# A change to a kernel

A Trainium2 kernel in Tile for eight cores. Each change is traced through the code before it is run; then its result is given, and at the end why.

## The inputs

From the reference program:

~~~python
kernel_name = 'mk_seq_postln_d1_jaxref_r4_9c2f24'
_drawn_inputs = setup_float32
def setup_float32(seed: int=0):
    np.random.seed(seed)
    _w = jnp.asarray
    def _L0_attn_setup():
        import jax, jax.numpy as jnp
        import numpy as np
        D_MODEL = 256
        NUM_HEADS = 16
        BATCH = 2
        SEQ = 512
        def _trunc_normal(key, shape, std):
            return jax.random.truncated_normal(key, -3.0, 3.0, shape, dtype=jnp.float32) * std
        key = jax.random.key(0)
        kx, kq, kk, kv, ko = jax.random.split(key, 5)
        std = (2.0 / (D_MODEL + D_MODEL)) ** 0.5
        return {'X': jax.random.normal(kx, (BATCH, SEQ, D_MODEL), dtype=jnp.float32), 'q_proj': _trunc_normal(kq, (D_MODEL, D_MODEL), std), 'k_proj': _trunc_normal(kk, (D_MODEL, D_MODEL), std), 'v_proj': _trunc_normal(kv, (D_MODEL, D_MODEL), std), 'o_proj': _trunc_normal(ko, (D_MODEL, D_MODEL), std)}
    _L0_attn_in = _L0_attn_setup()
    def _L0_ffn_setup():
        import jax, jax.numpy as jnp
        import numpy as np
        NUM_HEADS = 16
        TOP_K = 2
        key = jax.random.key(0)
        ks = jax.random.split(key, 5)
        B, S, D, E = (4, 512, 256, 8)
        scale = 0.02
        return {'x': jax.random.normal(ks[0], (B, S, D), dtype=jnp.float32), 'W_qkv': jax.random.normal(ks[1], (D, 3 * D), dtype=jnp.float32) * scale, 'b_qkv': jnp.zeros((3 * D,), dtype=jnp.float32), 'W_gate': jax.random.normal(ks[2], (D, E), dtype=jnp.float32) * scale, 'b_gate': jnp.zeros((E,), dtype=jnp.float32), 'W_experts': jax.random.normal(ks[3], (E, D, D), dtype=jnp.float32) * scale, 'b_experts': jnp.zeros((E, D), dtype=jnp.float32)}
    _L0_ffn_in = _L0_ffn_setup()
    _d = {'L0_attn_X': _L0_attn_in['X'], 'L0_attn_q_proj': _L0_attn_in['q_proj'], 'L0_attn_k_proj': _L0_attn_in['k_proj'], 'L0_attn_v_proj': _L0_attn_in['v_proj'], 'L0_attn_o_proj': _L0_attn_in['o_proj'], 'L0_ffn_W_qkv': _L0_ffn_in['W_qkv'], 'L0_ffn_b_qkv': _L0_ffn_in['b_qkv'], 'L0_ffn_W_gate': _L0_ffn_in['W_gate'], 'L0_ffn_b_gate': _L0_ffn_in['b_gate'], 'L0_ffn_W_experts': _L0_ffn_in['W_experts'], 'L0_ffn_b_experts': _L0_ffn_in['b_experts']}
    _x0 = _d['L0_attn_X']
    _d['L0_attn_X'] = jax.random.normal(jax.random.fold_in(jax.random.key(0), 1), (4, 2048, 256), dtype=_x0.dtype)
    del _x0
    return _d
def setup_float32(seed=0):
    import zlib
    import numpy as np
    out = dict(_drawn_inputs(seed))
    spreads = {'L0_ffn_b_qkv': (0.0, 0.1), 'L0_ffn_b_gate': (0.0, 0.1), 'L0_ffn_b_experts': (0.0, 0.33)}
    factors = {'L0_ffn_W_qkv': 4.558}
    for name, (base, spread) in spreads.items():
        noise = np.random.default_rng([zlib.crc32(name.encode()), seed]).standard_normal(out[name].shape)
        drawn = base * np.exp(spread * noise) if base else spread * noise
        out[name] = jnp.asarray(drawn.astype(out[name].dtype))
    for name, factor in factors.items():
        out[name] = (out[name] * factor).astype(out[name].dtype)
    return out
def setup_inputs():
    return {k: jnp.asarray(v).astype(jnp.bfloat16) for k, v in setup_float32(0).items()}
~~~

## The kernel

This version passes the check below. Parts that the changes do not touch are left out, as marked.

~~~python
import numpy as np
import concourse.bass as bass
from concourse import mybir
from concourse.kernels.custom_comms.subchip_allgather import tile_subchip_allgather
BF = mybir.dt.bfloat16
F32 = mybir.dt.float32
U32 = mybir.dt.uint32
AF = mybir.ActivationFunctionType
ALU = mybir.AluOpType
AX = mybir.AxisListType
PSUM = bass.MemoryType.PSUM
NPBF = mybir.dt.np(BF)
BIG = 30000.0
EPS = 1e-5
SCALE = 0.25
ONES2 = 0x3F803F80
LAG = 2
SLOT = 1815
def input_shard_spec():
    return {"L0_attn_X": (("core_a", "core_b"), None, None)}
class Lane:
    def __init__(self):
        self.q = []
    def add(self, cols, dve, name, fn, due=1e6):
        self.q.append((cols, dve, name, fn, due))
    def due(self):
        return min(x[4] - 0.75 * i for i, x in enumerate(self.q))
class Stream:
    def __init__(self, nc, ps, pp, lanes, done):
        self.nc, self.ps, self.pp, self.lanes, self.done = nc, ps, pp, lanes, done
        self.slot, self.pend, self.free, self.credit = 0, [], 0.0, 0.0
    def step(self, lane, at):
        cols, dve, name, fn, _ = lane.q.pop(0)
        fn()
        self.done.add(name)
        pe = cols * 0.833 + (107 if cols else 0)
        self.credit -= pe
        self.free = max(self.free, at) + pe + dve + 250
    def need(self, name):
        if name is None or name in self.done:
            return
        lane = next(l for l in self.lanes if any(x[2] == name for x in l.q))
        while name not in self.done:
            self.step(lane, self.slot * SLOT)
    def bg(self, off):
        at = self.slot * SLOT + off
        if self.free > at + 150 or self.credit < 250:
            return
        ready = [lane for lane in self.lanes if lane.q]
        if ready:
            self.step(min(ready, key=Lane.due), at)
    def run(self, u):
        if self.slot % 10 == 0: print("SLOT", self.slot, [len(l.q) for l in self.lanes])
        nc = self.nc
        for n in u["need"]:
            self.need(n)
        s = [self.ps.tile([128, 1024], F32, name="s", tag="s") for _ in range(2)]
        p = self.pp.tile([128, 2048], BF, name="p", tag="p")
        u["qk"](s)
        w = u["width"]
        for i in range(2):
            if w == 512:
                nc.scalar.activation(p[:, i * 1024:(i + 1) * 1024], s[i][:], AF.Exp, scale=SCALE)
            else:
                nc.scalar.activation(p[:, i * 1024:(i + 1) * 1024].rearrange("p (b c) -> p b c", b=2)[:, :, 0:w],
                                     s[i][:].rearrange("p (b c) -> p b c", b=2)[:, :, 0:w], AF.Exp, scale=SCALE)
        u["mask"](p)
        self.credit = min(max(self.credit, -300) + 740, 900)
        self.free = min(self.free, self.slot * SLOT + 600)
        self.pend.append((self.slot, u, p))
        self.bg(540)
        self.pv(self.slot - LAG)
        self.bg(1610)
        self.slot += 1
    def pv(self, upto, force=False):
        closed = False
        while self.pend and self.pend[0][0] <= upto:
            _, u, p = self.pend[0]
            if u["first"] and closed and not force:
                break
            self.pend.pop(0)
            for n in u["vneed"]:
                self.need(n)
            u["pv"](p)
            if u["done"]:
                u["done"]()
                closed = True
    def finish(self):
        print("LEFT", [(len(l.q), l.q[:1]) for l in self.lanes])
        for l in self.lanes:
            while l.q:
                self.step(l, self.slot * SLOT)
        while self.pend:
            self.pv(self.slot, True)
def kernel(tc, ins, outs):
    nc = tc.nc
    X = ins["L0_attn_X"]
# ... lines 98 to 114 left out
    c_qaug = nc.inline_tensor(qaug_d.astype(NPBF), name="c_qaug")
    c_aug = nc.inline_tensor(np.concatenate([ak, kind[:, 0:512]], 1).astype(NPBF), name="c_aug")
    c_qind = nc.inline_tensor(qind.astype(NPBF), name="c_qind")
    c_iota = nc.inline_tensor(np.tile(np.arange(8.0), (128, 1)).astype(np.float32), name="c_iota")
    ag_in = [nc.dram_tensor(f"ag_in{i}", [128, 4096], BF) for i in range(2)]
    ag_out = [nc.dram_tensor(f"ag_out{i}", [2, 128, 4096], BF) for i in range(2)]
    urgent, prep, own, fill = Lane(), Lane(), Lane(), Lane()
    done = set()
    with (
        tc.tile_pool(name="c", bufs=1) as cp,
        tc.tile_pool(name="p", bufs=LAG + 2) as pp,
        tc.tile_pool(name="w", bufs=2) as wp,
        tc.tile_pool(name="s", bufs=3, space=PSUM) as ps,
        tc.tile_pool(name="a", bufs=1, space=PSUM) as pa,
        tc.tile_pool(name="m", bufs=1, space=PSUM) as pm,
        tc.manual_schedule(),
    ):
        stream = Stream(nc, ps, pp, [urgent, prep, own, fill], done)
        def const(shape, dt, name, tag=None):
            return cp.tile(shape, dt, name=name, tag=tag or name)
        def bank(dt=F32, n=512, name="m"):
            return pm.tile([128, n], dt, name=name, tag="m")
        idb = const([128, 128], BF, "idb")
        xs = [const([128, 8, 256], BF, f"xs{t}") for t in range(2)]
# ... lines 139 to 142 left out
        wo = const([128, 2, 256], BF, "wo")
        def wload(eng, t, name):
            eng.dma_start(out=t[:], in_=ins[name].rearrange("(r p) d -> p r d", p=128))
        nc.sync.dma_start(out=idb[:], in_=c_id[:])
        wload(nc.scalar, wk, "L0_attn_k_proj")
        wload(nc.scalar, wq, "L0_attn_q_proj")
        pid = nc.sync.partition_id()
        half = nc.sync.snap(pid % 2)
        who = [half, 1 - half]
        def xload(t, j0):
            nc.sync.dma_start(
                out=xs[t][:, j0:j0 + 4, :],
                in_=xv[bass.ds(who[t], 1), :, j0:j0 + 4, :].rearrange("o p j d -> p (o j) d"))
# ... lines 156 to 178 left out
        iota8 = const([128, 8], F32, "iota8")
# ... lines 180 to 190 left out
        V1 = const([128, 2, 8, 16, 32], BF, "V1")
# ... lines 192 to 195 left out
        def u32(ap):
            return ap.bitcast(U32)
# ... lines 198 to 209 left out
        dummy = wp.tile([128, 8], F32, name="dummy", tag="dummy")
        nc.scalar.activation(dummy[:], warm[:, 0:8], AF.Exp)
        wps = ps.tile([128, 1024], F32, name="wps", tag="s")
        for i in range(5):
            nc.tensor.matmul(wps[:, 0:512], lhsT=warm[:, 0:128], rhs=warm[:], start=True, stop=True)
        def copy(eng, o, i):
            if eng == "v":
                nc.vector.tensor_copy(o, i)
            else:
                nc.scalar.copy(o, i)
        def wtrans(src, dst, padded, eng, s):
            for r in range(2):
                for kt in range(2):
                    nc.tensor.transpose(s[:, (kt * 2 + r) * 128:(kt * 2 + r + 1) * 128],
                                        src[:, r, kt * 128:(kt + 1) * 128], idb[:])
            if padded:
                copy(eng, dst[:].rearrange("p k h c -> p (k h) c")[:, :, 0:16],
                     s[:].rearrange("p (m c) -> p m c", c=16))
            else:
                copy(eng, dst[:].rearrange("p k c -> p (k c)"), s[:])
        wvT = const([128, 2, 256], BF, "wvT")
        woT = const([128, 2, 256], BF, "woT")
        xT = const([128, 2, 2, 1024], BF, "xT")
        KT1 = const([128, 4, 2, 1024], BF, "KT1")
        QT1 = const([128, 4, 1024], BF, "QT1")
        def start_bank(i, dt=F32):
            if i % 2:
                return bank(dt)
            return pa.tile([128, 512], dt, name="sb", tag="acc")
        def xtrans(j0, t, kt, eng, s):
            for j in range(4):
                nc.tensor.transpose(s[:, j * 128:(j + 1) * 128], xs[t][:, j0 + j, kt * 128:(kt + 1) * 128], idb[:])
            copy(eng, xT[:, kt, t, j0 * 128:(j0 + 4) * 128], s[:])
        def proj_k(h2, g, t, eng, m):
            c = slice(h2 * 512, h2 * 512 + 512)
            for kt in range(2):
                nc.tensor.matmul(m[:], lhsT=wkT[:, kt, 4 * g:4 * g + 4, :], rhs=xT[:, kt, t, c],
                                 start=(kt == 0), stop=(kt == 1 and t == 0))
            if t == 1:
                nc.tensor.matmul(m[:], lhsT=ak_s, rhs=kind_s[:, c], start=False, stop=True)
            copy(eng, KT1[:, g, t, c], m[:])
        def proj_q(h2, g, eng, m):
            c = slice(h2 * 512, h2 * 512 + 512)
            for kt in range(2):
                nc.tensor.matmul(m[:], lhsT=wqT[:, kt, 4 * g:4 * g + 4, :], rhs=xT[:, kt, 0, c],
                                 start=(kt == 0), stop=False)
            nc.tensor.matmul(m[:], lhsT=ak_s, rhs=qind_s[:, c], start=False, stop=True)
            copy(eng, QT1[:, g, c], m[:])
        def sbank(dt=F32):
            return ps.tile([128, 512], dt, name="sbk", tag="s")
        def proj_k_half(qt, g, t):
            c = slice(qt * 256, qt * 256 + 256)
            m = bank()
            for kt in range(2):
                nc.tensor.matmul(m[:, 0:256], lhsT=wkT[:, kt, 4 * g:4 * g + 4, :], rhs=xT[:, kt, t, c],
                                 start=(kt == 0), stop=(kt == 1))
            if t == 1:
                nc.vector.tensor_tensor(KT1[:, g, t, c], m[:, 0:256], kaug[:, c], ALU.add)
            else:
                nc.vector.tensor_copy(KT1[:, g, t, c], m[:, 0:256])
        def proj_q_half(qt, g):
            c = slice(qt * 256, qt * 256 + 256)
            m = bank()
            for kt in range(2):
                nc.tensor.matmul(m[:, 0:256], lhsT=wqT[:, kt, 4 * g:4 * g + 4, :], rhs=xT[:, kt, 0, c],
                                 start=(kt == 0), stop=(kt == 1))
            nc.vector.tensor_tensor(QT1[:, g, c], m[:, 0:256], qaug[:, c], ALU.add)
        def proj_v_half(t, j):
            m = bank()
            for kt in range(2):
                nc.tensor.matmul(m[:, 0:256], lhsT=xT[:, kt, t, j * 128:(j + 1) * 128], rhs=wvT[:, kt, :],
                                 start=(kt == 0), stop=(kt == 1))
            nc.vector.tensor_copy(V1[:, t, j, :, 0:16], m[:, 0:256].rearrange("p (m c) -> p m c", c=16))
# ... lines 283 to 290 left out
        proj_k(0, 0, 1, "v", start_bank(0))
        wtrans(wv, wvT, False, "a", start_bank(1, BF))
        def b2col():
            m = bank()
            for i in range(2):
                for g in range(4):
                    nc.tensor.matmul(m[:, i * 4 + g:i * 4 + g + 1], lhsT=b2r[:, i, 4 * g:4 * g + 4, :],
                                     rhs=ones_r[:, 0:1], start=True, stop=True)
            nc.vector.tensor_copy(b2c[:], m[:, 0:8])
        def vbias():
            m = bank()
            nc.tensor.matmul(m[:, 0:256], lhsT=ones_r[:], rhs=bqkv_r[:, 512:768], start=True, stop=True)
            nc.tensor.matmul(m[:, 256:264], lhsT=ones_r[:], rhs=bg_r[:], start=True, stop=True)
            nc.vector.tensor_copy(vb[:], m[:, 0:264])
        b2c = const([128, 8], F32, "b2c")
        vb = const([128, 264], F32, "vb")
        def wprep():
            for i in range(2):
                dst = (wq2, wk2)[i]
                for kt in range(2):
                    nc.gpsimd.tensor_copy(dst[:, kt, :, 0:16],
                                          wqkv[:, kt, i * 256:i * 256 + 256].rearrange("p (h c) -> p h c", c=16))
                nc.gpsimd.tensor_copy(b2r[:, i, :, 0:16],
                                      bqkv_r[:, i * 256:i * 256 + 256].rearrange("p (h c) -> p h c", c=16))
        def prep_v(j):
            for t in range(2):
                prep.add(512, 340, f"v{t}{j}", lambda t=t: proj_v_half(t, j), 2 + t + j if j < 4 else 28 + j - 4)
        def prep_k(qt, g):
            for t in range(2):
                prep.add(512, 340, f"k{qt}{g}{t}", lambda t=t: proj_k_half(qt, g, t),
                         5 * g if qt < 2 else 28 + 13 * g)
        def prep_q(qt, g):
            prep.add(512, 340, f"q{qt}{g}", lambda: proj_q_half(qt, g), 5 * g if qt < 2 else 20 + 13 * g)
        for j in range(4):
            prep_v(j)
        for g in range(1, 4):
            for qt in range(2):
                prep_q(qt, g)
            for qt in range(2):
                prep_k(qt, g)
        prep.add(512, 350, "woT", lambda: wtrans(wo, woT, False, "v", bank(BF)), 24)
        for t in range(2):
            for kt in range(2):
                prep.add(512, 350, f"xt{t}{kt}", lambda t=t, kt=kt: xtrans(4, t, kt, "v", bank(BF)), 20 + 4 * t)
        for g in range(4):
            for qt in (2, 3):
                prep_q(qt, g)
            for qt in (2, 3):
                prep_k(qt, g)
                if g == 0:
                    prep_v(2 * qt)
                    prep_v(2 * qt + 1)
        prep.add(0, 0, "wprep", wprep)
        prep.add(100, 200, "b2c", b2col)
        prep.add(400, 350, "vb", vbias)
        def l1_phase(T, fin):
            banks = []
            for j in range(4 * T):
                banks.append([(0, j, 0)])
                banks.append([(1, j, 0)])
            b = 4 * T
            banks += [[(0, b, 0)], [(1, b, 0)],
                      [(0, b + 1, 1), (0, b + 3, 3)], [(1, b + 1, 1), (1, b + 3, 3)],
                      [(0, b + 2, 2), (1, b + 2, 2)]]
            for g in range(4):
                acc = {}
                for bi, bk in enumerate(banks):
                    stream.run(l1_pass(T, g, bk, bi == 0, bi == len(banks) - 1, acc, fin))
        def l1_pass(T, g, bk, first, last, acc, fin):
            need = [] if (T == 0 and g == 0) else [f"q{2 * T + i}{g}" for i in range(2)]
            vneed = []
            for t, j, s in bk:
                if (j // 4, g) != (0, 0):
                    need.append(f"k{j // 2}{g}{t}")
                vneed.append(f"v{t}{j}")
            pieces, c = [], 0
            for (t, j, s) in bk:
                pieces.append((t, j, s, c, 512 - 128 * s))
                c += 512 - 128 * s
            row = lambda h: slice(32 * h, 32 * h + 32)
            def qk(sc):
                for t, j, s, c, n in pieces:
                    for h in range(4):
                        c0 = (h % 2) * 512 + c
                        nc.tensor.matmul(sc[h // 2][:, c0:c0 + n], lhsT=KT1[row(h), g, t, j * 128:(j + 1) * 128],
                                         rhs=QT1[row(h), g, T * 512 + 128 * s:T * 512 + 512], start=True, stop=True)
            def mask(p):
                for t, j, s, c, n in pieces:
                    if t == 0 and j >= 4 * T:
                        for i in range(2):
                            v = p[:, 1024 * i:1024 * i + 1024].rearrange("p (b c) -> p b c", b=2)[:, :, c:c + 128]
                            nc.gpsimd.affine_select(out=v, in_=v, pattern=[[0, 2], [1, 128]], compare_op=ALU.is_ge,
                                                    fill=0.0, base=0, channel_multiplier=-1)
            def pv(p):
                if first:
                    acc["t"] = pa.tile([128, 512], F32, name="acc", tag="acc")
                for i, (t, j, s, c, n) in enumerate(pieces):
                    for h in range(4):
                        nc.tensor.matmul(acc["t"][row(h), 128 * s:512], lhsT=V1[:, t, j, 4 * g + h, :],
                                         rhs=p[:, h * 512 + c:h * 512 + c + n], start=first and i == 0,
                                         stop=last and i == len(pieces) - 1)
# ... lines 392 to 399 left out
        oTn = const([128, 4, 2, 128], BF, "oTn")
        groups = [list(range(8))]
        pairs = [[0, 1], [2, 3], [4, 5], [6, 7]]
        def ln_stats(y, nq, splits):
            mv = wp.tile([128, nq, 2], F32, name="mv", tag=f"mv{nq}")
            for q in range(nq):
                nc.vector.bn_aggr(mv[:, q, :], y[:, q].rearrange("p s c -> p (s c)"))
            rs = wp.tile([128, nq, 1], F32, name="rs", tag=f"rs{nq}")
            nc.vector.tensor_scalar(rs[:], mv[:, :, 1:2], EPS, None, ALU.add)
            rr = wp.tile([128, nq, 1], F32, name="rr", tag=f"rr{nq}")
            nc.gpsimd.tensor_tensor(rr[:], rs[:], neghalf[:, 0:nq].rearrange("p (q o) -> p q o", o=1), ALU.pow)
            return mv, rr
        def normed(ob, nq, put):
            m = bank(BF)
            for q in range(nq):
                nc.tensor.transpose(m[:, q * 128:(q + 1) * 128], ob[:, q * 128:(q + 1) * 128], idb[:])
            mm = m[:, 0:nq * 128].rearrange("p (q h c) -> p q h c", h=4, c=32)
            r = wp.tile([128, 4, 4, 1], F32, name="rl", tag="rl")
            nc.vector.reciprocal(r[:, 0:nq], mm[:, :, :, 16:17])
            put(mm[:, :, :, 0:16], r)
        def l1_fin(T):
            def fin(g, t):
                ob = wp.tile([128, 512], BF, name="ob", tag="ob")
                nc.vector.tensor_copy(ob[:], t[:])
                def put(v, r):
                    nc.vector.tensor_tensor(on1[:, :, 4 * g:4 * g + 4, :], v, r[:].to_broadcast([128, 4, 4, 16]), ALU.mult)
                urgent.add(512, 600, f"on{T}{g}", lambda: normed(ob, 4, put), stream.slot + 2)
                if g == 3:
                    l1_tail(T)
            return fin
        def l1_otr(q0):
            m = bank(BF)
            for q in range(2):
                for k in range(2):
                    nc.tensor.transpose(m[:, (q * 2 + k) * 128:(q * 2 + k + 1) * 128],
                                        on1[:, q0 + q, 8 * k:8 * k + 8, :].rearrange("p h c -> p (h c)"), idb[:])
            nc.vector.tensor_copy(oTn[:, q0:q0 + 2].rearrange("p q k c -> p (q k c)"), m[:])
        lnst = {}
        def l1_oproj(T, q0):
            stream.need("woT")
            m = bank()
            for q in range(2):
                for k in range(2):
                    nc.tensor.matmul(m[:, q * 256:(q + 1) * 256], lhsT=oTn[:, q0 + q, k, :], rhs=woT[:, k, :],
                                     start=(k == 0), stop=(k == 1))
            b = 4 * T + q0
            y = wp.tile([128, 2, 256], F32, name="y", tag="y")
            nc.vector.tensor_tensor(y[:], m[:].rearrange("p (q d) -> p q d", q=2), xs[0][:, b:b + 2, :], ALU.add)
            st = wp.tile([128, 2, 1, 6], F32, name="st", tag="st")
            for q in range(2):
                nc.vector.bn_stats(st[:, q, 0, :], y[:, q, :])
            lnst[T, q0] = (y,) + ln_stats(st, 2, 1)
        def l1_norm(T, q0):
            y, mv, rr = lnst[T, q0]
            b = 4 * T + q0
            for q in range(2):
                nc.vector.tensor_scalar(x1f[:, b + q, :], y[:, q, :], mv[:, q, 0:1], rr[:, q, :],
                                        ALU.subtract, ALU.mult)
            nc.gpsimd.tensor_copy(x1b[:, b:b + 2, :], x1f[:, b:b + 2, :])
        def l1_x1T(T, q0):
            b = 4 * T + q0
            m = bank(BF)
            for q in range(2):
                for k in range(2):
                    nc.tensor.transpose(m[:, (k * 2 + q) * 128:(k * 2 + q + 1) * 128],
                                        x1b[:, b + q, k * 128:(k + 1) * 128], idb[:])
            nc.vector.tensor_copy(x1T[:, :, b * 128:(b + 2) * 128], m[:].rearrange("p (k q) -> p k q", k=2))
        def q2_proj(T, g, hh):
            stream.need("vb")
            m = bank()
            c = slice(T * 512 + hh * 256, T * 512 + hh * 256 + 256)
            for kt in range(2):
                nc.tensor.matmul(m[:, 0:256], lhsT=wq2[:, kt, 4 * g:4 * g + 4, :], rhs=x1T[:, kt, c],
                                 start=(kt == 0), stop=(kt == 1))
            nc.vector.tensor_scalar(QT2[:, g, c], m[:, 0:256], b2c[:, g:g + 1], None, ALU.add)
# ... lines 475 to 477 left out
        def k2_proj(T, g, hh):
            stream.need("vb")
            m = bank()
            c = slice(hh * 256, hh * 256 + 256)
            for kt in range(2):
                nc.tensor.matmul(m[:, 0:256], lhsT=wk2[:, kt, 4 * g:4 * g + 4, :],
                                 rhs=x1T[:, kt, T * 512 + hh * 256:T * 512 + hh * 256 + 256],
                                 start=(kt == 0), stop=(kt == 1))
            nc.vector.tensor_scalar(kst[:, g, c], m[:, 0:256], b2c[:, 4 + g:5 + g], None, ALU.add)
        def v2_proj(T, a):
            m = bank()
            for kt in range(2):
                nc.tensor.matmul(m[:, 0:256], lhsT=x1T[:, kt, (4 * T + a) * 128:(4 * T + a + 1) * 128],
                                 rhs=wqkv[:, kt, 512:768], start=(kt == 0), stop=(kt == 1))
            nc.vector.tensor_tensor(vst[:, a, :, 0:16], m[:, 0:256].rearrange("p (m c) -> p m c", c=16),
                                    vb[:, 0:256].rearrange("p (m c) -> p m c", c=16), ALU.add)
        def gather(T):
            nc.sync.dma_start(out=ag_in[T][:, 0:2048], in_=kst[:].rearrange("p g k -> p (g k)"))
            nc.sync.dma_start(out=ag_in[T][:, 2048:4096], in_=vst[:].rearrange("p k h c -> p (k h c)"))
            tile_subchip_allgather(tc, ag_out[T][:], ag_in[T][:], replica_groups=pairs)
            for r in range(2):
                c = T * 1024 + r * 512
                nc.sync.dma_start(out=KT2[:, :, c:c + 512], in_=ag_out[T][r][:, 0:2048].rearrange("p (g k) -> p g k", g=4))
                nc.sync.dma_start(out=V2[:, T * 8 + 4 * r:T * 8 + 4 * r + 4].rearrange("p k h c -> p (k h c)"),
                                  in_=ag_out[T][r][:, 2048:4096])
        def l1_tail(T):
            due = (34, 96)[T]
            for q0 in (0, 2):
                urgent.add(512, 350, "", lambda q0=q0: l1_otr(q0), due)
            for q0 in (0, 2):
                urgent.add(1024, 1500, "", lambda q0=q0: l1_oproj(T, q0), due)
            for q0 in (0, 2):
                urgent.add(0, 500, "", lambda q0=q0: l1_norm(T, q0), due)
            def rest():
                due = (50, 112)[T]
                for q0 in (0, 2):
                    own.add(512, 350, f"x1T{T}{q0}", lambda q0=q0: l1_x1T(T, q0), due)
                for hh in range(2):
                    for g in range(4):
                        own.add(512, 340, "", lambda g=g, hh=hh: k2_proj(T, g, hh), due)
                    for a in (2 * hh, 2 * hh + 1):
                        own.add(512, 340, "", lambda a=a: v2_proj(T, a), due)
                own.add(0, 0, f"KV{T}", lambda: gather(T), due)
                for g in range(4):
                    for hh in range(2):
                        own.add(512, 340, f"Q2{T}{g}{hh}", lambda g=g, hh=hh: q2_proj(T, g, hh), (72, 104)[T] + 8 * g)
                moe_all(T)
            urgent.add(0, 0, "", rest, due)
        cmb = const([128, 8, 8], F32, "cmb")
        macc = const([128, 8, 256], F32, "macc", "xT")
        def gate(T):
            stream.need(f"x1T{T}2")
            b0 = 4 * T
            m = bank()
            for q in range(4):
                for kt in range(2):
                    nc.tensor.matmul(m[:, q * 8:q * 8 + 8], lhsT=x1T[:, kt, (b0 + q) * 128:(b0 + q + 1) * 128],
                                     rhs=wg[:, kt, :], start=(kt == 0), stop=(kt == 1))
            lg = wp.tile([128, 4, 8], F32, name="lg", tag="lg")
            for q in range(4):
                nc.vector.tensor_tensor(lg[:, q, :], m[:, q * 8:q * 8 + 8], vb[:, 256:264], ALU.add)
            mx = wp.tile([128, 4, 8], F32, name="mx", tag="mx")
            ix = wp.tile([128, 4, 8], U32, name="ix", tag="ix")
            for q in range(4):
                nc.vector.max(mx[:, q, :], lg[:, q, :])
            for q in range(4):
                nc.vector.max_index(ix[:, q, :], mx[:, q, :], lg[:, q, :])
            ixf = wp.tile([128, 4, 2], F32, name="ixf", tag="ixf")
            nc.vector.tensor_copy(ixf[:], ix[:, :, 0:2])
            sh = wp.tile([128, 4, 8], F32, name="sh", tag="sh")
            nc.vector.tensor_tensor(sh[:], lg[:], mx[:, :, 0:1].to_broadcast([128, 4, 8]), ALU.subtract)
            ex = wp.tile([128, 4, 8], F32, name="ex", tag="ex")
            fill.q.insert(0, (0, 0, "", lambda: gate2(T, sh, ex, ixf), 1e6))
        def gate2(T, sh, ex, ixf):
            nc.scalar.activation(ex[:], sh[:], AF.Exp)
            fill.q.insert(0, (0, 2700, "", lambda: gate3(T, ex, ixf), 1e6))
        def gate3(T, ex, ixf):
            b0 = 4 * T
            sm = wp.tile([128, 4, 1], F32, name="sm", tag="sm")
            nc.vector.reduce_sum(sm[:], ex[:], axis=AX.X)
            rsm = wp.tile([128, 4, 1], F32, name="rsm", tag="rsm")
            nc.vector.reciprocal(rsm[:], sm[:])
            sel = wp.tile([128, 4, 8], F32, name="sel", tag="sel")
            se2 = wp.tile([128, 4, 8], F32, name="se2", tag="se2")
            for q in range(4):
                nc.vector.tensor_scalar(sel[:, q, :], iota8[:], ixf[:, q, 0:1], None, ALU.is_equal)
                nc.vector.scalar_tensor_tensor(se2[:, q, :], iota8[:], ixf[:, q, 1:2], sel[:, q, :],
                                               ALU.is_equal, ALU.add)
            nc.vector.tensor_tensor(ex[:], ex[:], rsm[:].to_broadcast([128, 4, 8]), ALU.mult)
            nc.vector.tensor_tensor(cmb[:, b0:b0 + 4, :], ex[:], se2[:], ALU.mult)
            cb = wp.tile([128, 4, 8], BF, name="cb", tag="cb")
            nc.vector.tensor_copy(cb[:], cmb[:, b0:b0 + 4, :])
            fill.q.insert(0, (512, 350, "", lambda: gate4(T, cb), 1e6))
        def gate4(T, cb):
            m = bank(BF)
            for q in range(4):
                nc.tensor.transpose(m[0:8, q * 128:(q + 1) * 128], cb[:, q, :], idb[:])
            cT = wp.tile([8, 512], BF, name="cT", tag="cT")
            nc.vector.tensor_copy(cT[:], m[0:8, :])
            fill.q.insert(0, (600, 600, "", lambda: gate5(T, cT, 0), 1e6))
            fill.q.insert(1, (600, 600, "", lambda: gate5(T, cT, 2), 1e6))
        def gate5(T, cT, q0):
            m = bank()
            for q in range(2):
                nc.tensor.matmul(m[:, q * 256:(q + 1) * 256], lhsT=cT[:, (q0 + q) * 128:(q0 + q + 1) * 128],
                                 rhs=be_s[:], start=True, stop=True)
            b = 4 * T + q0
            nc.vector.tensor_tensor(macc[:, b:b + 2, :], m[:].rearrange("p (q d) -> p q d", q=2),
                                    x1f[:, b:b + 2, :], ALU.add)
        def moe(b, e):
            m = bank()
            for kt in range(2):
                nc.tensor.matmul(m[:, 0:256], lhsT=x1T[:, kt, b * 128:(b + 1) * 128], rhs=we[:, kt, e, :],
                                 start=(kt == 0), stop=(kt == 1))
            nc.vector.scalar_tensor_tensor(macc[:, b, :], m[:, 0:256], cmb[:, b, e:e + 1], macc[:, b, :],
                                           ALU.mult, ALU.add)
        def moe_all(T):
            fill.add(200, 2200, f"gate{T}", lambda: gate(T))
            for q in range(4):
                for e in range(8):
                    fill.add(512, 400, f"moe{T}{q}{e}", lambda q=q, e=e: moe(4 * T + q, e))
        def l2_pass(q0, nq, g, kbs, first, last, acc, fin):
            need = [f"Q2{q0 // 512}{g}{h}" for h in range(q0 % 512 // 256, (q0 % 512 + nq + 255) // 256)]
            need += [f"KV{kb // 8}" for kb in kbs]
            row = lambda h: slice(32 * h, 32 * h + 32)
            def qk(sc):
                for i, kb in enumerate(kbs):
                    for h in range(4):
                        c0 = (h % 2) * 512 + i * nq
                        nc.tensor.matmul(sc[h // 2][:, c0:c0 + nq], lhsT=KT2[row(h), g, kb * 128:(kb + 1) * 128],
                                         rhs=QT2[row(h), g, q0:q0 + nq], start=True, stop=True)
            def pv(p):
                if first:
                    acc["t"] = pa.tile([128, 512], F32, name="acc2", tag="acc")
                for i, kb in enumerate(kbs):
                    for h in range(4):
                        c0 = h * 512 + i * nq
                        nc.tensor.matmul(acc["t"][row(h), 0:nq], lhsT=V2[:, kb, 4 * g + h, :], rhs=p[:, c0:c0 + nq],
                                         start=first and i == 0, stop=last and i == len(kbs) - 1)
            return dict(qk=qk, mask=lambda p: None, pv=pv, need=need, vneed=[], width=nq * len(kbs), first=first,
                        done=(lambda: fin(g, acc["t"])) if last else None)
        def l2_phase(q0, nq, kbs, fin):
            pack = 512 // nq
            for g in range(4):
                acc = {}
                for i in range(0, len(kbs), pack):
                    stream.run(l2_pass(q0, nq, g, kbs[i:i + pack], i == 0, i + pack >= len(kbs), acc, fin))
        oP = const([128, 2, 4, 512], F32, "oP", "KT1")
        def keep(T):
            def fin(g, t):
                nc.vector.tensor_copy(oP[:, T, g], t[:])
            return fin
        def l2_fin(q0, nq, tail=False):
            nb = nq // 128
            b = q0 // 128
            y = const([128, nb, 256], F32, f"y{q0}", f"y2_{q0}")
            st = const([128, nb, 4, 6], F32, f"st{q0}", f"st2_{q0}")
            mine = const([128, nb, 256], BF, f"mine{q0}", f"mine_{q0}")
            def fin(g, t):
                ob = wp.tile([128, 512], BF, name="ob", tag="ob")
                c0 = q0 % 512
                nc.vector.tensor_tensor(ob[:, 0:nq], t[:, 0:nq], oP[:, q0 // 512, g, c0:c0 + nq], ALU.add)
                def put(v, r):
                    if tail:
                        for q in range(nb):
                            stream.need(f"moe{b // 4}{(b + q) % 4}7")
                    c = slice(64 * g, 64 * g + 64)
                    nc.vector.tensor_tensor(y[:, :, c].rearrange("p q (h c) -> p q h c", c=16), v,
                                            r[:, 0:nb].to_broadcast([128, nb, 4, 16]), ALU.mult)
                    if tail:
                        nc.vector.tensor_tensor(y[:, :, c], y[:, :, c], macc[:, b:b + nb, c], ALU.add)
                        for q in range(nb):
                            nc.vector.bn_stats(st[:, q, g, :], y[:, q, c])
                if tail and g == 3:
                    normed(ob, nb, put)
                    norm()
                    final()
                    return
                urgent.add(512, 700, "", lambda: normed(ob, nb, put), stream.slot + 2)
                if g == 3:
                    for q in range(nb):
                        fill.add(0, 1300, "", lambda q=q: late(q))
                    fill.add(0, 1500, "", norm)
                    fill.add(0, 0, "", final)
            def late(q):
                nc.vector.tensor_tensor(y[:, q, :], y[:, q, :], macc[:, b + q, :], ALU.add)
                for g in range(4):
                    nc.vector.bn_stats(st[:, q, g, :], y[:, q, 64 * g:64 * g + 64])
            def norm():
                mv, rr = ln_stats(st, nb, 4)
                for q in range(nb):
                    nc.vector.tensor_scalar(mine[:, q, :], y[:, q, :], mv[:, q, 0:1], rr[:, q, :],
                                            ALU.subtract, ALU.mult)
            def final():
                n = nb * 256
                ev = const([128, 8, n], BF, f"every{q0}", "V1" if nq == 512 else "QT1" if not tail else "ev")
                with tc.collective(replica_groups=groups, shared_outs=[ev[:]], sems=1) as cc:
                    inc = cc.remote_dma_broadcast_einops(ev[:], mine[:].rearrange("p q d -> p (q d)"),
                                                         remote_sem=cc.sems[0], repeat="R p f -> S p R f")
                    cc.wait_inc(cc.sems[0], inc, acquire=[ev[:]])
                for bb in range(4):
                    for t in range(2):
                        eng = (nc.sync, nc.scalar)[t] if tail else nc.sync
                        eng.dma_start(
                            out=out[bb].rearrange("(j t p) d -> t p j d", t=2, p=128)[t, :, b:b + nb, :],
                            in_=ev[:, 2 * bb + t, :].rearrange("p (j d) -> p j d", j=nb))
            return fin
        l1_phase(0, l1_fin(0))
        l1_phase(1, l1_fin(1))
        l2_phase(0, 512, list(range(0, 8)), keep(0))
        l2_phase(512, 512, list(range(0, 8)), keep(1))
        l2_phase(0, 512, list(range(8, 16)), l2_fin(0, 512))
        l2_phase(512, 256, list(range(8, 16)), l2_fin(512, 256))
        l2_phase(768, 256, list(range(8, 16)), l2_fin(768, 256, True))
        stream.finish()
~~~

## The check

Each version is built for the chip and then run in the instruction-level simulator with its race detector on. The run must end, and the outputs must be finite and agree with the reference within bounds. A version can fail by a data race, a semaphore race, a deadlock, NaN or inf, wrong values, a read of memory that it has not written, or a refusal by the build. The simulator fills memory that was never written with NaN and refuses most reads of bytes that still belong to an earlier tile. Tile gives a tile its slot at its first write; tiles of one tag take their slots in the order in which the code first writes them, while other ready work may be reordered; a deadlock over slots is found when the kernel is built.

## Change 1, to the kernel above

~~~diff
--- before.py
+++ after.py
@@ -21,16 +21,16 @@
 class Lane:
     def __init__(self):
         self.q = []
-    def add(self, cols, dve, name, fn, due=1e6):
-        self.q.append((cols, dve, name, fn, due))
+    def add(self, cols, dve, name, fn, due=1e6, after=0.0):
+        self.q.append((cols, dve, name, fn, due, after))
     def due(self):
         return min(x[4] - 0.75 * i for i, x in enumerate(self.q))
 class Stream:
     def __init__(self, nc, ps, pp, lanes, done):
         self.nc, self.ps, self.pp, self.lanes, self.done = nc, ps, pp, lanes, done
-        self.slot, self.pend, self.free, self.credit = 0, [], 0.0, 0.0
+        self.slot, self.pend, self.free, self.credit, self.early = 0, [], 0.0, 0.0, {}
     def step(self, lane, at):
-        cols, dve, name, fn, _ = lane.q.pop(0)
+        cols, dve, name, fn, _, _ = lane.q.pop(0)
         fn()
         self.done.add(name)
         pe = cols * 0.833 + (107 if cols else 0)
@@ -46,11 +46,10 @@
         at = self.slot * SLOT + off
         if self.free > at + 150 or self.credit < 250:
             return
-        ready = [lane for lane in self.lanes if lane.q]
+        ready = [lane for lane in self.lanes if lane.q and lane.q[0][5] <= at]
         if ready:
             self.step(min(ready, key=Lane.due), at)
     def run(self, u):
-        if self.slot % 10 == 0: print("SLOT", self.slot, [len(l.q) for l in self.lanes])
         nc = self.nc
         for n in u["need"]:
             self.need(n)
@@ -66,9 +65,12 @@
                                      s[i][:].rearrange("p (b c) -> p b c", b=2)[:, :, 0:w], AF.Exp, scale=SCALE)
         u["mask"](p)
         self.credit = min(max(self.credit, -300) + 740, 900)
-        self.free = min(self.free, self.slot * SLOT + 600)
+        self.free = min(self.free, self.slot * SLOT + 2700)
         self.pend.append((self.slot, u, p))
-        self.bg(540)
+        if self.slot in self.early:
+            self.early[self.slot]()
+        else:
+            self.bg(540)
         self.pv(self.slot - LAG)
         self.bg(1610)
         self.slot += 1
@@ -86,7 +88,6 @@
                 u["done"]()
                 closed = True
     def finish(self):
-        print("LEFT", [(len(l.q), l.q[:1]) for l in self.lanes])
         for l in self.lanes:
             while l.q:
                 self.step(l, self.slot * SLOT)
@@ -118,7 +119,7 @@
     c_iota = nc.inline_tensor(np.tile(np.arange(8.0), (128, 1)).astype(np.float32), name="c_iota")
     ag_in = [nc.dram_tensor(f"ag_in{i}", [128, 4096], BF) for i in range(2)]
     ag_out = [nc.dram_tensor(f"ag_out{i}", [2, 128, 4096], BF) for i in range(2)]
-    urgent, prep, own, fill = Lane(), Lane(), Lane(), Lane()
+    urgent, prep, misc, own, fill = Lane(), Lane(), Lane(), Lane(), Lane()
     done = set()
     with (
         tc.tile_pool(name="c", bufs=1) as cp,
@@ -129,7 +130,7 @@
         tc.tile_pool(name="m", bufs=1, space=PSUM) as pm,
         tc.manual_schedule(),
     ):
-        stream = Stream(nc, ps, pp, [urgent, prep, own, fill], done)
+        stream = Stream(nc, ps, pp, [urgent, prep, misc, own, fill], done)
         def const(shape, dt, name, tag=None):
             return cp.tile(shape, dt, name=name, tag=tag or name)
         def bank(dt=F32, n=512, name="m"):
@@ -314,15 +315,22 @@
                                       bqkv_r[:, i * 256:i * 256 + 256].rearrange("p (h c) -> p h c", c=16))
         def prep_v(j):
             for t in range(2):
-                prep.add(512, 340, f"v{t}{j}", lambda t=t: proj_v_half(t, j), 2 + t + j if j < 4 else 28 + j - 4)
+                prep.add(512, 340, f"v{t}{j}", lambda t=t: proj_v_half(t, j), 28 + j - 4)
+        def first_v(j, i):
+            m = start_bank(i)
+            for t in range(2):
+                for kt in range(2):
+                    nc.tensor.matmul(m[:, t * 256:(t + 1) * 256], lhsT=xT[:, kt, t, j * 128:(j + 1) * 128],
+                                     rhs=wvT[:, kt, :], start=(kt == 0), stop=(kt == 1))
+            nc.vector.tensor_copy(V1[:, :, j, :, 0:16], m[:].rearrange("p (t h c) -> p t h c", t=2, c=16))
+            for t in range(2):
+                done.add(f"v{t}{j}")
         def prep_k(qt, g):
             for t in range(2):
                 prep.add(512, 340, f"k{qt}{g}{t}", lambda t=t: proj_k_half(qt, g, t),
                          5 * g if qt < 2 else 28 + 13 * g)
         def prep_q(qt, g):
             prep.add(512, 340, f"q{qt}{g}", lambda: proj_q_half(qt, g), 5 * g if qt < 2 else 20 + 13 * g)
-        for j in range(4):
-            prep_v(j)
         for g in range(1, 4):
             for qt in range(2):
                 prep_q(qt, g)
@@ -340,9 +348,10 @@
                 if g == 0:
                     prep_v(2 * qt)
                     prep_v(2 * qt + 1)
-        prep.add(0, 0, "wprep", wprep)
-        prep.add(100, 200, "b2c", b2col)
-        prep.add(400, 350, "vb", vbias)
+        misc.add(0, 0, "wprep", wprep, 34)
+        misc.add(100, 200, "b2c", b2col, 38)
+        misc.add(400, 350, "vb", vbias, 38)
+        stream.early = {0: lambda: (first_v(0, 0), first_v(1, 1)), 1: lambda: (first_v(3, 0), first_v(2, 1))}
         def l1_phase(T, fin):
             banks = []
             for j in range(4 * T):
@@ -423,7 +432,7 @@
                 nc.vector.tensor_copy(ob[:], t[:])
                 def put(v, r):
                     nc.vector.tensor_tensor(on1[:, :, 4 * g:4 * g + 4, :], v, r[:].to_broadcast([128, 4, 4, 16]), ALU.mult)
-                urgent.add(512, 600, f"on{T}{g}", lambda: normed(ob, 4, put), stream.slot + 2)
+                urgent.add(512, 600, f"on{T}{g}", lambda: normed(ob, 4, put), stream.slot + 2, stream.slot * SLOT + 2300)
                 if g == 3:
                     l1_tail(T)
             return fin
@@ -507,7 +516,7 @@
             for q0 in (0, 2):
                 urgent.add(1024, 1500, "", lambda q0=q0: l1_oproj(T, q0), due)
             for q0 in (0, 2):
-                urgent.add(0, 500, "", lambda q0=q0: l1_norm(T, q0), due)
+                urgent.add(0, 700, "", lambda q0=q0: l1_norm(T, q0), due)
             def rest():
                 due = (50, 112)[T]
                 for q0 in (0, 2):
@@ -534,8 +543,8 @@
                     nc.tensor.matmul(m[:, q * 8:q * 8 + 8], lhsT=x1T[:, kt, (b0 + q) * 128:(b0 + q + 1) * 128],
                                      rhs=wg[:, kt, :], start=(kt == 0), stop=(kt == 1))
             lg = wp.tile([128, 4, 8], F32, name="lg", tag="lg")
-            for q in range(4):
-                nc.vector.tensor_tensor(lg[:, q, :], m[:, q * 8:q * 8 + 8], vb[:, 256:264], ALU.add)
+            nc.vector.tensor_tensor(lg[:], m[:, 0:32].rearrange("p (q e) -> p q e", e=8),
+                                    vb[:, 256:264].rearrange("p (o e) -> p o e", o=1).to_broadcast([128, 4, 8]), ALU.add)
             mx = wp.tile([128, 4, 8], F32, name="mx", tag="mx")
             ix = wp.tile([128, 4, 8], U32, name="ix", tag="ix")
             for q in range(4):
@@ -547,10 +556,10 @@
             sh = wp.tile([128, 4, 8], F32, name="sh", tag="sh")
             nc.vector.tensor_tensor(sh[:], lg[:], mx[:, :, 0:1].to_broadcast([128, 4, 8]), ALU.subtract)
             ex = wp.tile([128, 4, 8], F32, name="ex", tag="ex")
-            fill.q.insert(0, (0, 0, "", lambda: gate2(T, sh, ex, ixf), 1e6))
+            fill.q.insert(0, (0, 0, "", lambda: gate2(T, sh, ex, ixf), 1e6, 0.0))
         def gate2(T, sh, ex, ixf):
             nc.scalar.activation(ex[:], sh[:], AF.Exp)
-            fill.q.insert(0, (0, 2700, "", lambda: gate3(T, ex, ixf), 1e6))
+            fill.q.insert(0, (0, 2000, "", lambda: gate3(T, ex, ixf), 1e6, 0.0))
         def gate3(T, ex, ixf):
             b0 = 4 * T
             sm = wp.tile([128, 4, 1], F32, name="sm", tag="sm")
@@ -559,23 +568,23 @@
             nc.vector.reciprocal(rsm[:], sm[:])
             sel = wp.tile([128, 4, 8], F32, name="sel", tag="sel")
             se2 = wp.tile([128, 4, 8], F32, name="se2", tag="se2")
-            for q in range(4):
-                nc.vector.tensor_scalar(sel[:, q, :], iota8[:], ixf[:, q, 0:1], None, ALU.is_equal)
-                nc.vector.scalar_tensor_tensor(se2[:, q, :], iota8[:], ixf[:, q, 1:2], sel[:, q, :],
-                                               ALU.is_equal, ALU.add)
+            io = iota8[:].rearrange("p (o e) -> p o e", o=1).to_broadcast([128, 4, 8])
+            nc.vector.tensor_tensor(sel[:], io, ixf[:, :, 0:1].to_broadcast([128, 4, 8]), ALU.is_equal)
+            nc.vector.tensor_tensor(se2[:], io, ixf[:, :, 1:2].to_broadcast([128, 4, 8]), ALU.is_equal)
+            nc.vector.tensor_tensor(se2[:], se2[:], sel[:], ALU.add)
             nc.vector.tensor_tensor(ex[:], ex[:], rsm[:].to_broadcast([128, 4, 8]), ALU.mult)
             nc.vector.tensor_tensor(cmb[:, b0:b0 + 4, :], ex[:], se2[:], ALU.mult)
             cb = wp.tile([128, 4, 8], BF, name="cb", tag="cb")
             nc.vector.tensor_copy(cb[:], cmb[:, b0:b0 + 4, :])
-            fill.q.insert(0, (512, 350, "", lambda: gate4(T, cb), 1e6))
+            fill.q.insert(0, (512, 350, "", lambda: gate4(T, cb), 1e6, 0.0))
         def gate4(T, cb):
             m = bank(BF)
             for q in range(4):
                 nc.tensor.transpose(m[0:8, q * 128:(q + 1) * 128], cb[:, q, :], idb[:])
             cT = wp.tile([8, 512], BF, name="cT", tag="cT")
             nc.vector.tensor_copy(cT[:], m[0:8, :])
-            fill.q.insert(0, (600, 600, "", lambda: gate5(T, cT, 0), 1e6))
-            fill.q.insert(1, (600, 600, "", lambda: gate5(T, cT, 2), 1e6))
+            fill.q.insert(0, (600, 600, "", lambda: gate5(T, cT, 0), 1e6, 0.0))
+            fill.q.insert(1, (600, 600, "", lambda: gate5(T, cT, 2), 1e6, 0.0))
         def gate5(T, cT, q0):
             m = bank()
             for q in range(2):
@@ -635,12 +644,12 @@
             mine = const([128, nb, 256], BF, f"mine{q0}", f"mine_{q0}")
             def fin(g, t):
                 ob = wp.tile([128, 512], BF, name="ob", tag="ob")
+                if tail:
+                    for q in range(nb):
+                        stream.need(f"moe{b // 4}{(b + q) % 4}7")
                 c0 = q0 % 512
                 nc.vector.tensor_tensor(ob[:, 0:nq], t[:, 0:nq], oP[:, q0 // 512, g, c0:c0 + nq], ALU.add)
                 def put(v, r):
-                    if tail:
-                        for q in range(nb):
-                            stream.need(f"moe{b // 4}{(b + q) % 4}7")
                     c = slice(64 * g, 64 * g + 64)
                     nc.vector.tensor_tensor(y[:, :, c].rearrange("p q (h c) -> p q h c", c=16), v,
                                             r[:, 0:nb].to_broadcast([128, nb, 4, 16]), ALU.mult)
@@ -653,7 +662,7 @@
                     norm()
                     final()
                     return
-                urgent.add(512, 700, "", lambda: normed(ob, nb, put), stream.slot + 2)
+                urgent.add(512, 700, "", lambda: normed(ob, nb, put), stream.slot + 2, stream.slot * SLOT + 2300)
                 if g == 3:
                     for q in range(nb):
                         fill.add(0, 1300, "", lambda q=q: late(q))
@@ -669,18 +678,24 @@
                     nc.vector.tensor_scalar(mine[:, q, :], y[:, q, :], mv[:, q, 0:1], rr[:, q, :],
                                             ALU.subtract, ALU.mult)
             def final():
-                n = nb * 256
-                ev = const([128, 8, n], BF, f"every{q0}", "V1" if nq == 512 else "QT1" if not tail else "ev")
-                with tc.collective(replica_groups=groups, shared_outs=[ev[:]], sems=1) as cc:
-                    inc = cc.remote_dma_broadcast_einops(ev[:], mine[:].rearrange("p q d -> p (q d)"),
-                                                         remote_sem=cc.sems[0], repeat="R p f -> S p R f")
-                    cc.wait_inc(cc.sems[0], inc, acquire=[ev[:]])
-                for bb in range(4):
-                    for t in range(2):
-                        eng = (nc.sync, nc.scalar)[t] if tail else nc.sync
-                        eng.dma_start(
-                            out=out[bb].rearrange("(j t p) d -> t p j d", t=2, p=128)[t, :, b:b + nb, :],
-                            in_=ev[:, 2 * bb + t, :].rearrange("p (j d) -> p j d", j=nb))
+                np_ = nb if tail else 1
+                k = nb // np_
+                n = k * 256
+                ev = [const([128, 8, n], BF, f"every{q0}_{i}",
+                            "V1" if nq == 512 else "QT1" if not tail else f"ev{i}") for i in range(np_)]
+                with tc.collective(replica_groups=groups, shared_outs=[e[:] for e in ev], sems=np_) as cc:
+                    incs = [cc.remote_dma_broadcast_einops(
+                        ev[i][:], mine[:, i * k:(i + 1) * k].rearrange("p q d -> p (q d)"),
+                        remote_sem=cc.sems[i], repeat="R p f -> S p R f") for i in range(np_)]
+                    for i in range(np_):
+                        cc.wait_inc(cc.sems[i], incs[i], acquire=[ev[i][:]])
+                for i in range(np_):
+                    for bb in range(4):
+                        for t in range(2):
+                            eng = (nc.sync, nc.scalar)[t] if tail else nc.sync
+                            eng.dma_start(
+                                out=out[bb].rearrange("(j t p) d -> t p j d", t=2, p=128)[t, :, b + i * k:b + i * k + k, :],
+                                in_=ev[i][:, 2 * bb + t, :].rearrange("p (j d) -> p j d", j=k))
             return fin
         l1_phase(0, l1_fin(0))
         l1_phase(1, l1_fin(1))
~~~

### Trace

**Step 1. The hunks.**
- `Lane.add` and every `q.insert` carry a sixth field, `after`. `step` unpacks six, `bg` skips a lane whose head has `after > at`.
- The cap on `free` rises from 600 to 2700. `early` replaces `bg(540)` where a slot has an entry. The prints go.
- New lane `misc` takes `wprep`, `b2c`, `vb` out of `prep`.
- `first_v(j, i)` writes `V1[:, :, j, :, 0:16]` from tag "acc" or "m". `prep_v` for j 0 to 3 is gone.
- `normed` entries get `after = slot*SLOT + 2300`.
- The gate uses broadcast `tensor_tensor` forms on `lg`, `sel`, `se2`.
- The tail `need` of moe moves ahead of the `ob` write.
- `final` splits the tail into `ev0`, `ev1` with two semaphores.

**Step 2. first_v.** Slot 0 runs j=0 in "acc" and j=1 in "m"; slot 1 runs j=3 and j=2. Each bank gets t=0 start/stop on columns 0:256, then t=1 on 256:512. The second `start` clears the bank's written bits, but the t=0 sum is already complete, and the Trainium skill's PSUM page says that only bits are cleared. The copy is [128,2,16,16] on both sides, fp32 PSUM to bf16 SBUF on the Vector engine, which is legal. Does `V1` arrive before its readers? The first `pv` is at slot 2 (LAG 2), and all eight names v00 to v13 are in `done` by slot 1. The "acc" tile is copied out before `acc["t"]` is first written.

**Step 3. vb and the misc lane.** `q2_proj` and `k2_proj` call `stream.need("vb")`. `need` finds the lane that holds the name and steps wprep, b2c, vb in order. `v2_proj` follows four `k2_proj` in `own`. `gate` has no need for vb, yet sits in `fill` at due 1e6 while misc is at 34 to 38, so misc empties first. Whether `wq2` or `wk2` shares a tag with something prep still reads is in the omitted lines.

**Step 4. macc on the tag of xT.** `gate5` writes `macc` first; the readers of `xT` are all in `prep`, whose dues are at most 67 and whose `after` is 0. `bg` therefore never takes `fill` while prep has entries. The only `need` into fill is moe at the tail. That closes the reuse.

**Step 5. Does a delayed `normed` fall behind its own `late`?** In `l2_fin`, g == 3 adds `normed` to urgent with `after = slot*SLOT + 2300`, and `late`, `norm`, `final` to fill. The next call is `bg(1610)` in the same slot, where urgent is not ready. If fill were empty beforehand, `late(0)` would read `y` columns 192:256 unwritten. Slots: 20 + 52 + 32 + 32 = 136, then 32 to 168, 16 to 184, 16 to 200. The two dangerous calls are at slots 169 and 185.

How full is fill then? A moe costs 533.5 + 400 + 250 = 1184. Taken at 1610 it leaves `free` at 2794, which is 979 in the next slot: above 690, so `bg(540)` refuses, and `bg(1610)` accepts. Prep entries leave 918. The rate is thus about one entry per slot; tiny entries, or a forced need, allow an extra.

Entries in all before layer 2: prep 18 + 5 + 32 = 55, misc 3, and per T urgent 11, own 23, fill 38, so 202. At slot 72 the needs for Q2000, Q2001 and KV0 force the count to about 89 (55 + 3 + 11 + 3 + 17). Left: 113, plus three `normed` by slot 169. From 72 to 169 there are 97 slots, with about one extra for `rest`, `KV1` and `gate2` against the losses at `gate` and `gate3`. Fill then holds at least roughly 15 entries at slot 169.

To slot 185 come one `normed`, four `late`, `norm`, `final` and three `normed`, ten in all, against 16 slots: about 8 remain. All of them stand ahead of the new `late`, since fill is a FIFO. By the next slot's 540 mark (2355 ≥ 2300) urgent is ready and has the lower due. The order holds by a modest margin of count, with no explicit dependency.

**Step 6. Does the delay jam the two `ob` slots?** Layer 1 fins fall at 6, 11, 16, 21. on00 has due 8; prep's minimum is 7 at slot 7, 7.75 at slot 8, and 8.5 at slot 9, so on00 runs at 9. on01 (due 13) meets 11 and 11.75 at slots 13 and 14; slot 15 forces k030 and is blocked; at slot 16 prep stands at 14 and on01 runs. The fin at 16 precedes it, but only ob01 and ob02 are live. Slot 20 forces up to q30 and blocks the bg. At 21 ob03 is written with only ob02 live, then on02 and on03 run. The next fin is at 34; the tail's seven entries (minimum due 29.5) clear in the forties, and on10 precedes the fin at 60. No third `ob` is ever wanted.

**Step 7. Other urgent ordering.** `l1_tail` entries stand behind on{T}3 in the same lane, and only the head is tested, so `on1` is complete before `l1_otr`. `rest` fills own only after both `l1_norm`.

**Step 8. Gate arithmetic.** `lg` reads m columns 0:32 as [128,4,8] against a step-0 view of vb: one PSUM input, one SBUF. `sel` and `se2` compare `iota8` with ranks 0 and 1 per q, then add: the same 0/1 mask as before. Writer `ixf` precedes them. The output of `se2` over its own input is element for element.

**Step 9. Tail need moved.** At slot 189 fin g=0 calls need for moe127 and moe137 before writing `ob`. Those bodies use tag "m" only and `acc["t"]` stays held. Reads of `macc` in `put` and at g=3 come afterwards. `oP` was written by `keep`.

**Step 10. final.** Tail: np_=2, k=1, n=256; two tiles of 8·256·2 = 4096 bytes replace one of 8192. Broadcast i reads `mine[:, i:i+1]` as [128,256] and raises `sems[i]`; each has its own `wait_inc` with `acquire` of its tile, so neither increment can meet the other's wait. Stores take b+i with [128,1,256] on both sides, covering blocks 6 and 7. Non-tail gives np_=1 and the old shapes; QT1 is 8192 bytes and so is its `ev`. How the collective builder treats two `shared_outs` is not printed.

**Step 11. Weighing.** No printed line yields a certain fault. The riskiest access is `late` reading `y` after a delayed `normed`; it closes because `fill.add` appends behind entries still queued at slots 169 and 185. What remains open is the unseen tags of the layer 2 weights and the two-part collective. The forecast is that the version passes.

Verdict before the run: it passes the check (chance of passing: 79 in 100).

### Result

The version passed the check.

## Why change 1 passed

A near version deadlocked:

~~~text
concourse.bass_interp.DeadlockException: Deadlock detected!
Tile m_4567 (needed by I-4568, InstMatmult from kernel.py::599) is waiting for a slot of tag 'm' (without tag= or offset=, a tile's tag is its name) of pool 'm' (bufs=1); all of that tag's slots are held by m_4562.
If the tiles on a line above must be live at the same time, raise bufs= for their tag or give some of them another tag.
Core 0, ins I-4569, InstMatmult from kernel.py::599 deadlocked waiting for instruction I-4568, InstMatmult from kernel.py::599 to start in instruction I-4569
[cut]
~~~

From that version to this one:

~~~diff
--- before.py
+++ after.py
@@ -645,10 +645,10 @@
             def fin(g, t):
                 ob = wp.tile([128, 512], BF, name="ob", tag="ob")
+                if tail:
+                    for q in range(nb):
+                        stream.need(f"moe{b // 4}{(b + q) % 4}7")
                 c0 = q0 % 512
                 nc.vector.tensor_tensor(ob[:, 0:nq], t[:, 0:nq], oP[:, q0 // 512, g, c0:c0 + nq], ALU.add)
                 def put(v, r):
-                    if tail:
-                        for q in range(nb):
-                            stream.need(f"moe{b // 4}{(b + q) % 4}7")
                     c = slice(64 * g, 64 * g + 64)
                     nc.vector.tensor_tensor(y[:, :, c].rearrange("p q (h c) -> p q h c", c=16), v,
~~~

The riskiest place is the tail's forced `moe` steps. In the near version `stream.need(...)` stood inside `put`. `normed` calls `put` after `m = bank(BF)`, with its transposes already written, and `put` has still to read that bank through `v`. If a `moe` is outstanding, `need` emits it there. Its `m = bank()` wants the same tag "m", with `bufs=1`, and its matmul waits for a slot whose release lies behind the later read of `v`.

The message names a matmul's tile `m_4567` waiting while `m_4562` holds the only slot. These are likely the `moe` bank and `normed`'s bank.

Here the loop stands at the head of `fin`, before `ob` is written and before `normed` takes a bank. The moe bodies take and drain "m" one after another. When `put` runs, nothing is left to force.

The original kernel also had `need` inside `put`. Its cap `self.slot * SLOT + 600` is below the 690 at which `bg(540)` refuses, so up to two entries could go per slot. Likely all moe names were then in `done` and `need` returned at once. Cap 2700 slows the drain.

The rule comes from the message and the code: with the order fixed by `tc.manual_schedule()`, a one-buffer tile's last access must not stand behind work that waits for the next tile's first write. The deadlock was found over slots, so nothing reached a chip.

The trace in hindsight. The forecast was right. Step 9 decided it, but only in part: it says the bodies "use tag "m" only" without stating that no "m" tile is live at `fin`, or that one is live inside `put`.

Step 4 is false: "the readers of `xT` are all in `prep`". `first_v` and the printed opening call `proj_k(0, 0, 1, ...)` read it too, both long before `macc`.

Step 5's counts of 202, 89 and 113 recount correctly. Its "about 8 remain" is one below its own 15 + 10 - 16 = 9. Six of those are `late`, `norm` and `final`, so the moe would likely be gone before the first tail `normed`. The near run points to more left. Step 11 calls `late` reading `y` the riskiest access; the near run shows that the place of the tail's `need` was the greater risk.

Step 10's doubt about two `shared_outs` is settled for the simulator. Step 3's `wq2` and `wk2` tags rested on left-out lines.

To carry over. When a change slows a background queue, find each forced drain such as `stream.need` and check whether the caller holds an unread tile of a one-buffer tag that the forced bodies allocate.
